# Causal masking of the attention row-maxima pass moved from TensorE to VectorE

A Trainium2 kernel in raw Bass, reviewed for correctness before it was run.

## The reference

~~~python
import numpy as np
import jax
import jax.numpy as jnp
def _softmax(x, axis=-1):
    return jax.nn.softmax(x, axis=axis)
def _gelu(x):
    return jax.nn.gelu(x, approximate=True)
def _silu(x):
    return jax.nn.silu(x)
def _sigmoid(x):
    return jax.nn.sigmoid(x)
def _layernorm(x, axis=-1, eps=1e-05):
    m = jnp.mean(x, axis=axis, keepdims=True)
    v = jnp.var(x, axis=axis, keepdims=True)
    return (x - m) / jnp.sqrt(v + eps)
def _scatter_add(tgt, idx, src, axis=0):
    return tgt.at[idx].add(src)
def _segment_sum(src, seg, n):
    return jax.ops.segment_sum(src, seg, n)
kernel_name = 'mk_adaln_d1_jaxref_r4_6dfda8'
def setup_inputs(seed: int=0):
    np.random.seed(seed)
    _w = jnp.asarray
    def _L0_attn_setup():
        import jax, jax.numpy as jnp
        import numpy as np
        N_HEADS = 16
        EMBED = 256
        HEAD = EMBED // N_HEADS
        key = jax.random.key(seed)
        k1, k2, k3, k4, k5 = jax.random.split(key, 5)
        x = jax.random.normal(k1, (2, 512, EMBED), dtype=jnp.float32)
        s_in = 1.0 / np.sqrt(EMBED)
        W_qkv = jax.random.uniform(k2, (3 * EMBED, EMBED), minval=-s_in, maxval=s_in, dtype=jnp.float32)
        b_qkv = jax.random.uniform(k3, (3 * EMBED,), minval=-s_in, maxval=s_in, dtype=jnp.float32)
        W_out = jax.random.uniform(k4, (EMBED, EMBED), minval=-s_in, maxval=s_in, dtype=jnp.float32)
        b_out = jax.random.uniform(k5, (EMBED,), minval=-s_in, maxval=s_in, dtype=jnp.float32)
        return {'x': x, 'W_qkv': W_qkv, 'b_qkv': b_qkv, 'W_out': W_out, 'b_out': b_out}
    _L0_attn_in = _L0_attn_setup()
    def _L0_ffn_setup():
        import jax, jax.numpy as jnp
        import numpy as np
        B, S, D, H = (8, 256, 256, 1024)
        E, R = (3, 8)
        SCALING = 1.0 / R
        def _mole(x, W, b, A, Bm, Rw):
            gates = jax.nn.softmax(jnp.einsum('bsd,de->bse', x, Rw), axis=-1)
            base = jnp.einsum('bsd,dh->bsh', x, W) + b
            z = jnp.einsum('bsd,edr->ebsr', x, A)
            zg = z * jnp.transpose(gates, (2, 0, 1))[..., None]
            lora = jnp.einsum('ebsr,erh->bsh', zg, Bm)
            return base + SCALING * lora
        key = jax.random.key(seed)
        ks = jax.random.split(key, 12)
        s = lambda k, shape, scale: jax.random.normal(k, shape, dtype=jnp.float32) * scale
        return {'x': s(ks[0], (B, S, D), 1.0), 'W1': s(ks[1], (D, H), D ** (-0.5)), 'b1': jnp.zeros((H,), jnp.float32), 'A1': s(ks[2], (E, D, R), D ** (-0.5)), 'B1': s(ks[3], (E, R, H), 0.0) + s(ks[4], (E, R, H), R ** (-0.5)), 'R1': s(ks[5], (D, E), D ** (-0.5)), 'W2': s(ks[6], (H, D), H ** (-0.5)), 'b2': jnp.zeros((D,), jnp.float32), 'A2': s(ks[7], (E, H, R), H ** (-0.5)), 'B2': s(ks[8], (E, R, D), R ** (-0.5)), 'R2': s(ks[9], (H, E), H ** (-0.5))}
    _L0_ffn_in = _L0_ffn_setup()
    _L0_c = _w((lambda *s: np.random.randn(*s).astype(np.float32) * 0.05)(2, 256))
    _L0_wmod = _w((lambda *s: np.random.randn(*s).astype(np.float32) * 0.05)(256, 6 * 256) * 256 ** (-0.5))
    _d = {'L0_attn_x': _L0_attn_in['x'], 'L0_attn_W_qkv': _L0_attn_in['W_qkv'], 'L0_attn_b_qkv': _L0_attn_in['b_qkv'], 'L0_attn_W_out': _L0_attn_in['W_out'], 'L0_attn_b_out': _L0_attn_in['b_out'], 'L0_ffn_W1': _L0_ffn_in['W1'], 'L0_ffn_b1': _L0_ffn_in['b1'], 'L0_ffn_A1': _L0_ffn_in['A1'], 'L0_ffn_B1': _L0_ffn_in['B1'], 'L0_ffn_R1': _L0_ffn_in['R1'], 'L0_ffn_W2': _L0_ffn_in['W2'], 'L0_ffn_b2': _L0_ffn_in['b2'], 'L0_ffn_A2': _L0_ffn_in['A2'], 'L0_ffn_B2': _L0_ffn_in['B2'], 'L0_ffn_R2': _L0_ffn_in['R2'], 'L0_c': _L0_c, 'L0_wmod': _L0_wmod}
    _x0 = _d['L0_attn_x']
    _d['L0_attn_x'] = jax.random.normal(jax.random.fold_in(jax.random.key(seed), 1), (2, 2048, 256), dtype=_x0.dtype)
    del _x0
    return _d
def reference(L0_attn_x, L0_attn_W_qkv, L0_attn_b_qkv, L0_attn_W_out, L0_attn_b_out, L0_ffn_W1, L0_ffn_b1, L0_ffn_A1, L0_ffn_B1, L0_ffn_R1, L0_ffn_W2, L0_ffn_b2, L0_ffn_A2, L0_ffn_B2, L0_ffn_R2, L0_c, L0_wmod):
    def _L0_attn_ref(x, W_qkv, b_qkv, W_out, b_out):
        import jax, jax.numpy as jnp
        import numpy as np
        N_HEADS = 16
        EMBED = 256
        HEAD = EMBED // N_HEADS
        n, seq_len, _ = x.shape
        qkv = x @ W_qkv.T + b_qkv
        q, k, v = jnp.split(qkv, 3, axis=2)
        def heads(t):
            return t.reshape(n, seq_len, N_HEADS, HEAD).transpose(0, 2, 1, 3)
        q, k, v = (heads(q), heads(k), heads(v))
        logits = jnp.einsum('bhqd,bhkd->bhqk', q, k) / jnp.sqrt(jnp.float32(HEAD))
        causal = jnp.tril(jnp.ones((seq_len, seq_len), dtype=bool))
        logits = jnp.where(causal[None, None], logits, -jnp.inf)
        attn = jax.nn.softmax(logits, axis=-1)
        o = jnp.einsum('bhqk,bhkd->bhqd', attn, v)
        o = o.transpose(0, 2, 1, 3).reshape(n, seq_len, EMBED)
        return o @ W_out.T + b_out
    def _L0_ffn_ref(x, W1, b1, A1, B1, R1, W2, b2, A2, B2, R2):
        import jax, jax.numpy as jnp
        import numpy as np
        B, S, D, H = (8, 256, 256, 1024)
        E, R = (3, 8)
        SCALING = 1.0 / R
        def _mole(x, W, b, A, Bm, Rw):
            gates = jax.nn.softmax(jnp.einsum('bsd,de->bse', x, Rw), axis=-1)
            base = jnp.einsum('bsd,dh->bsh', x, W) + b
            z = jnp.einsum('bsd,edr->ebsr', x, A)
            zg = z * jnp.transpose(gates, (2, 0, 1))[..., None]
            lora = jnp.einsum('ebsr,erh->bsh', zg, Bm)
            return base + SCALING * lora
        h = _mole(x, W1, b1, A1, B1, R1)
        h = jax.nn.relu(h)
        return _mole(h, W2, b2, A2, B2, R2)
    x = L0_attn_x
    mod = (_silu(L0_c) @ L0_wmod).reshape(L0_c.shape[0], 6, 1, -1)
    sa, ca, ga, sb, cb, gb = (mod[:, 0], mod[:, 1], mod[:, 2], mod[:, 3], mod[:, 4], mod[:, 5])
    ga = (2 * (ga >= 0) - 1) * jnp.maximum(jnp.abs(ga), 0.25)
    gb = (2 * (gb >= 0) - 1) * jnp.maximum(jnp.abs(gb), 0.25)
    h = _layernorm(x, axis=-1) * (1 + ca) + sa
    x = x + ga * _L0_attn_ref(h, L0_attn_W_qkv, L0_attn_b_qkv, L0_attn_W_out, L0_attn_b_out)
    h = _layernorm(x, axis=-1) * (1 + cb) + sb
    x = x + gb * _L0_ffn_ref(h, L0_ffn_W1, L0_ffn_b1, L0_ffn_A1, L0_ffn_B1, L0_ffn_R1, L0_ffn_W2, L0_ffn_b2, L0_ffn_A2, L0_ffn_B2, L0_ffn_R2)
    return x
_drawn_inputs = setup_inputs
def setup_inputs(seed=0):
    import zlib
    import numpy as np
    out = dict(_drawn_inputs(seed))
    spreads = {'L0_ffn_b1': (0.0, 0.469), 'L0_ffn_b2': (0.0, 1.518)}
    factors = {'L0_attn_W_qkv': 8.0,
     'L0_attn_b_qkv': 8.0,
     'L0_attn_W_out': 6.946,
     'L0_attn_b_out': 27.97,
     'L0_ffn_A1': 3.677,
     'L0_ffn_B1': 3.716,
     'L0_ffn_R1': 7.047,
     'L0_ffn_A2': 3.802,
     'L0_ffn_B2': 3.921,
     'L0_ffn_R2': 6.618}
    for name, (base, spread) in spreads.items():
        noise = np.random.default_rng([zlib.crc32(name.encode()), seed]).standard_normal(out[name].shape)
        drawn = base * np.exp(spread * noise) if base else spread * noise
        out[name] = jnp.asarray(drawn.astype(out[name].dtype))
    for name, factor in factors.items():
        out[name] = (out[name] * factor).astype(out[name].dtype)
    return out
~~~

## The kernel before

This version passed the check below.

Parts that the change does not touch are left out, as marked.

~~~python
from contextlib import ExitStack
import concourse.bass as bass
from concourse import mybir
P = 128
F32 = mybir.dt.float32
F32R = mybir.dt.float32r
BF16 = mybir.dt.bfloat16
ALU = mybir.AluOpType
ACT = mybir.ActivationFunctionType
AX = mybir.AxisListType.X
B, S, D = 2, 2048, 256
NH, HD = 16, 16
FF = 1024
E, R = 3, 8
ER = E * R
ZC = ER + E
ZP = ZC + 1
LR = 96
KC, FC = D // P, FF // P
T = B * S
BLK = 512
TT = BLK // P
NBLK = T // BLK
EPS = 1e-5
NEG = -3.0e38
GH = 4
NG = B * NH // GH
NPART = 3
QK_ROWS = 6 * HD
ST_ROWS = QK_ROWS + NPART
NJ = S // BLK
KT = [(J, t) for J in range(NJ) for t in range(4 * (J + 1))]
NKT = len(KT)
P_BUFS, PV_LAG = 4, 2
LAST_OF_J = {n: KT[n][0] for n in range(NKT) if n + 1 == NKT or KT[n + 1][0] != KT[n][0]}
FIRST_OF_J = {n: KT[n][0] for n in range(NKT) if KT[n][1] == 0}
# ... lines 37 to 48 left out
MU = max_units()
NMU = len(MU)
LAST_MU = {w: MU[w][0] for w in range(NMU) if w + 1 == NMU or MU[w + 1][0] != MU[w][0]}
S_BUFS = 3
T_LAG = 3
# ... lines 54 to 60 left out
EV = max_events()
NEV = len(EV)
assert NEV % S_BUFS == 0
SLOTS_OF_TILE = 3
AHEAD = 69
TURN_EVENT = [EV.index(("turn", J)) for J in range(NJ)]
NEAR_UNITS = [J for J in range(NJ) if TURN_EVENT[J] < AHEAD]
OWN_UNITS = [J for J in range(NJ) if TURN_EVENT[J] >= AHEAD]
INVERT_AT = NMU // 4
# ... lines 70 to 72 left out
SLOTS = event_slots()
UNREAD = (24, 58, 40, 12)
def alone(eng):
    eng.nop(nofuse=True)
def start_at_one(eng, sems):
    for s in sems:
        eng.sem_inc(s, 1)
def until(eng, sem, count):
    if not (isinstance(count, int) and count <= 0):
        eng.wait_ge(sem, count + 1)
def batch_of(nc, pair):
    return nc.s_assert_within(pair >> 1, 0, B - 1,
                              skip_runtime_bounds_check_because="there are NBLK / 2 = 4 pairs, two of each batch")
def by_blocks(step):
    def run(eng):
# ... lines 88 to 90 left out
        step(NBLK - 2, 0, NBLK // 2 - 1, NBLK // 2 - 1, True)
        step(NBLK - 1, 1, NBLK // 2 - 1, None, False)
    return run
def build_program(nc, x, cT, wmod, wqkvT, bqkv, bv, woutT, bout, w1, b1, ar1, bl1, w2, b2, ar2, bl2, out):
    qk_parts = nc.dram_tensor("qk_parts", [2, NPART, D, T], BF16, kind="Internal").ap()
    o_rows = nc.dram_tensor("o_rows", [NH, HD, T], F32, kind="Internal").ap()
    rden_rows = nc.dram_tensor("rden_rows", [NH, T], F32, kind="Internal").ap()
    with ExitStack() as whole:
        def sb(ctx, name, shape, dt=F32):
            return ctx.enter_context(nc.sbuf_tensor(name, shape, dt))
        def sem(name):
            return whole.enter_context(nc.semaphore(name))
        ps = whole.enter_context(nc.psum_tensor("ps", [P, 8, BLK], F32))
        def pair_of(ctx, name, shape):
            return tuple(sb(ctx, f"{name}_{x}", shape, F32R) for x in ("hi", "lo"))
        w1_p = pair_of(whole, "w1", [P, KC, FF])
        w2_p = pair_of(whole, "w2", [P, FC, D + ZP])
        wout_p = pair_of(whole, "wout", [P, KC, D])
        ar1_p = pair_of(whole, "ar1", [P, KC, ZP])
        bl1_s = sb(whole, "bl1_s", [LR, FF], F32R)
        bl2_s = sb(whole, "bl2_s", [LR, D], F32R)
        b1_sb = sb(whole, "b1_sb", [P, FC])
        gates = sb(whole, "gates", [P, 2, B, D])
        bout_sb = sb(whole, "bout_sb", [P, D])
        b2_sb = sb(whole, "b2_sb", [P, D])
        boutg = sb(whole, "boutg", [P, B, D])
        b2g = sb(whole, "b2g", [P, B, D])
        mod = sb(whole, "mod", [P, B, 4, KC])
        ident = sb(whole, "ident", [P, P])
        ident_bf = sb(whole, "ident_bf", [P, P], BF16)
        mask_k = sb(whole, "mask_k", [P, P], BF16)
        mask_q = sb(whole, "mask_q", [P, P], BF16)
        den = sb(whole, "den", [P, 2, 64])
        rden = sb(whole, "rden", [P, 2, 64])
        v_scope = whole.enter_context(ExitStack())
        v_nat = sb(v_scope, "v_nat", [P, T // P, D])
        proj = ExitStack()
        wqkv_p = pair_of(proj, "wqkv", [P, KC, 3 * D])
        bq_sb = sb(proj, "bq_sb", [P, 2 * KC])
        bv_sb = sb(proj, "bv_sb", [P, D])
        xs1 = sb(proj, "xs1", [P, 2, TT, D])
        w1_full = sb(proj, "w1_full", [P, KC, FF])
        w2_full = sb(proj, "w2_full", [P, FC, D + ZP])
        xb_in = x.rearrange("(n t p) d -> n p t d", t=TT, p=P)
        w_loaded, padded_loaded, ffn_loaded, zeroed, highs = (
            sem(n) for n in ("w_loaded", "padded_loaded", "ffn_loaded", "zeroed", "highs"))
        w_in = [sem("c_in"), sem("wmod_in"), sem("wqkv_in")]
        cols_done, rows_done = sem("cols_done"), sem("rows_done")
        exp_c, dve0, pool0, act0 = sem("exp_c"), sem("dve0"), sem("pool0"), sem("act0")
        rden_stored = sem("rden_stored")
        x_in = [sem(f"x_in{q}") for q in range(2)]
        parts_stored = [sem(f"parts_stored{q}") for q in range(2)]
        ffn_high, ffn_low = sem("ffn_high"), sem("ffn_low")
# ... lines 144 to 161 left out
        with ExitStack() as tmp, nc.Block() as block:
# ... lines 163 to 166 left out
            ones = sb(tmp, "ones", [P, P])
            zeros = sb(tmp, "zeros", [P, P])
            wmod_sb = sb(tmp, "wmod_sb", [P, KC, 6 * D])
            wqkv_sb = sb(tmp, "wqkv_sb", [P, KC, 3 * D])
# ... lines 171 to 193 left out
            def _(sp):
                for n, (dst, src) in enumerate(loads):
                    sp.dma_start(dst, src).then_inc(w_in[n] if n < 3 else w_loaded, 16)
                start_at_one(sp, credited)
                for n in range(2):
                    sp.dma_start(xs1[:, n], xb_in[n]).then_inc(x_in[n], 16)
                sp.wait_ge(zeroed, 4)
                for dst, src in padded_loads:
                    sp.dma_start(dst, src).then_inc(padded_loaded, 16)
                for dst, src in ffn_loads:
                    sp.dma_start(dst, src).then_inc(ffn_loaded, 16)
            @block.gpsimd
            def _(pool):
                pool.memset(ones[:], 1.0).then_inc(pool0, 1)
                pool.memset(zeros[:], 0.0).then_inc(pool0, 1)
                pool.wait_ge(pool0, 2)
                for dst in (ident, ident_bf):
                    pool.affine_select(out=dst[:], in_=ones[:], compare_op=ALU.is_equal, fill=0.0, base=0,
                                       pattern=[[-1, P]], channel_multiplier=1).then_inc(pool0, 1)
                pool.affine_select(out=mask_k[:], in_=zeros[:], compare_op=ALU.is_ge, fill=NEG, base=0,
                                   pattern=[[1, P]], channel_multiplier=-1).then_inc(pool0, 1)
                pool.affine_select(out=mask_q[:], in_=zeros[:], compare_op=ALU.is_ge, fill=NEG, base=0,
                                   pattern=[[-1, P]], channel_multiplier=1).then_inc(pool0, 1)
            @block.scalar
            def _(act):
                act.wait_ge(w_in[0], 16)
                act.activation(ec[:], c_sb[:], ACT.Exp, scale=-1.0).then_inc(exp_c, 1)
                for n, (full, (hi, _)) in enumerate(splits):
                    if n == 0:
                        act.wait_ge(w_in[2], 16)
                    if n == 1:
                        act.wait_ge(w_loaded, 16 * (len(loads) - 3))
                    if n == 2:
                        act.wait_ge(padded_loaded, 16 * len(padded_loads))
                    act.copy(hi[:], full[:]).then_inc(highs, 1)
                for full, stack in ((bl1_sb, bl1_s), (bl2_sb, bl2_s)):
                    act.copy(stack[:], full[:]).then_inc(highs, 1)
            @block.tensor
            def _(pe):
                pe.wait_ge(dve0, 3)
                pe.wait_ge(w_in[1], 16)
                for v, i in enumerate((1, 0, 4, 3)):
                    for m in range(KC):
# ... lines 237 to 251 left out
            def _(dve):
# ... lines 253 to 260 left out
                dve.wait_ge(w_in[0], 16)
                link(dve.tensor_scalar(ec[:], ec[:], 1.0, None, ALU.add))
                link(dve.reciprocal(ec[:], ec[:]))
                link(dve.tensor_tensor(silu[:], c_sb[:], ec[:], ALU.mult))
                dve.wait_ge(pool0, 2)
                for k in range(KC):
                    for b in range(B):
# ... lines 268 to 273 left out
                for v in range(4):
                    link(dve.tensor_scalar(mod[:, :, v, :].rearrange("p b m -> p m b"), cols[:, v],
                                           1.0 - v % 2, None, ALU.add))
                for n, (full, (hi, lo)) in enumerate(splits):
                    dve.wait_ge(highs, n + 1)
# ... lines 279 to 286 left out
        PASSES = ((0, 0), (0, 1), (1, 0))
# ... lines 288 to 293 left out
        def statistics(dve, link, xs, stats, mv, var_done):
# ... lines 295 to 297 left out
            for t in range(TT - 1):
                link(dve.bn_aggr(mv[:, t, :], stats[:, t, :]), wait=False)
            dve.bn_aggr(mv[:, TT - 1, :], stats[:, TT - 1, :]).then_inc(var_done, 1)
        def standardise(dve, link, f, xs, mv, rstd, xhat, std_done, xhat_done, turned):
# ... lines 302 to 304 left out
            for t in range(TT):
                last = dve.tensor_scalar(xhat[:, t, :], xs[:, t, :], mv[:, t, 0:1], rstd[:, t:t + 1],
                                         ALU.subtract, ALU.mult)
                if t < TT - 1:
                    link(last, wait=False)
            last.then_inc(xhat_done, 1)
        LN_LINKS = TT + TT - 1 + 1 + TT - 1
        with ExitStack() as tmp, nc.Block() as block:
# ... lines 313 to 324 left out
            T_BANK, V_BANK, QK_BANK = 0, 2, 4
# ... lines 326 to 380 left out
            def _(act):
# ... lines 382 to 384 left out
                def modulate(f, p, fb):
                    b = batch_of(nc, fb)
                    for k in range(KC):
# ... lines 388 to 391 left out
                        for out in (hf[:, k, :], hT[0][:, p, k, :]):
                            act.activation(out, ps[:, T_BANK + k, :], ACT.Identity,
                                           bias=mod[:, bass.ds(b, 1), 1, k],
                                           scale=mod[:, bass.ds(b, 1), 0, k]).then_inc(h_out, 1)
                def step(n, q, nb, fb, front):
                    if front:
# ... lines 398 to 400 left out
                    for c in range(2 * KC):
# ... lines 402 to 404 left out
                        for out in (qkf[:, c, :], parts[:, q, 0, c, :]):
                            act.activation(out, ps[:, QK_BANK + c, :], ACT.Identity,
                                           bias=bq_sb[:, c:c + 1],
                                           scale=(HD ** -0.5 if c < KC else 1.0)).then_inc(qk_out, 1)
                act.wait_ge(eps_set, 1)
                root(0)
# ... lines 411 to 435 left out
            def _(dve):
                def linker(base):
                    count = [0]
                    def link(ins, wait=True):
                        count[0] += 1
                        ins.then_inc(dve1, 1)
                        if wait:
                            until(dve, dve1, base + count[0])
                    return link
                def normalise(f, p, xf):
# ... lines 446 to 453 left out
                def step(n, q, nb, fb, front):
# ... lines 455 to 464 left out
                    dve.tensor_tensor(v_nat[:, bass.ds(n * TT, TT), :],
                                      ps[:, V_BANK:V_BANK + 2, :].rearrange("p a (t d) -> p (a t) d", t=2),
                                      bv_sb[:].unsqueeze(1).broadcast_to((P, TT, D)), ALU.add).then_inc(v_out, 1)
                dve.memset(eps[:], EPS).then_inc(eps_set, 1)
                normalise(0, 0, 0)
# ... lines 470 to 473 left out
        k_in, q_in, m_in = ([[sem(f"{n}_in{c}{J}") for J in range(NJ)] for c in range(2)] for n in "kqm")
        st_done, exp_done, pv_done, max_mm, max_red = (
            sem(n) for n in ("st_done", "exp_done", "pv_done", "max_mm", "max_red"))
        m_parts, gated = sem("m_parts"), sem("gated")
        o_out, v_wide, rden_done, ones_set = sem("o_out"), sem("v_wide"), sem("rden_done"), sem("ones_set")
        o_stored = [sem(f"o_stored{q}") for q in range(2)]
        den_in = [sem(f"den_in{q}") for q in range(2)]
        dve2 = sem("dve2")
        K_DMAS, Q_DMAS, O_DMAS = 6, 6, GH
        def invert(dve, s, c):
            for q in range(2):
                dve.wait_ge(den_in[q], (s + 1) * 32 * O_DMAS)
            until(dve, rden_stored, s * 16 * NJ)
            dve.reciprocal(rden[:, c, :], den[:, c, :]).then_inc(rden_done, 1)
        def store_rden(sp, s, c, hs):
            sp.wait_ge(rden_done, s + 1)
            for J in range(NJ):
                sp.dma_start(rden_rows[bass.ds(hs * GH, GH), c * S + J * BLK:c * S + (J + 1) * BLK],
                             rden[32 * J:32 * J + 32, c, :]).then_inc(rden_stored, 16)
        with ExitStack() as tmp, nc.Block() as block:
            kst = [sb(tmp, f"kst{q}", [P, NJ, GH, BLK], BF16) for q in range(2)]
            qst = [sb(tmp, f"qst{q}", [P, NJ, GH, BLK], BF16) for q in range(2)]
            vw = sb(tmp, "vw", [P, 2, S // P, GH, 2 * HD])
            prob = sb(tmp, "prob", [P, P_BUFS, GH, BLK])
            mx = sb(tmp, "mx", [P, GH, 4, NJ])
            negm = sb(tmp, "negm", [P, 2, GH * 4])
            mparts = sb(tmp, "mparts", [P, NPART, GH * 4], BF16)
            mT = sb(tmp, "mT", [NPART * GH * 4, NJ, P], BF16)
            o_sb = sb(tmp, "o_sb", [P, 2, BLK])
            S_BANK, O_BANK = 4, 7
            def load_q(sp, g, hg, J):
                c = g % 2
                for row, a in enumerate((0, 0, 0, 1, 1, 2)):
                    src = qk_parts[0, a, bass.ds(hg * (GH * HD), GH * HD),
                                   c * S + J * BLK:c * S + (J + 1) * BLK].rearrange("(h r) t -> r h t", r=HD)
                    sp.dma_start(qst[c][row * HD:(row + 1) * HD, J],
                                 src).then_inc(q_in[c][J], 16)
            def load_k(sp, g, hg, J):
                c = g % 2
                for row, a in enumerate((0, 1, 2, 0, 1, 0)):
                    src = qk_parts[1, a, bass.ds(hg * (GH * HD), GH * HD),
                                   c * S + J * BLK:c * S + (J + 1) * BLK].rearrange("(h r) t -> r h t", r=HD)
                    sp.dma_start(kst[c][row * HD:(row + 1) * HD, J],
                                 src).then_inc(k_in[c][J], 16)
            def bound_gates(dve):
                count = [0]
                def link(ins):
# ... lines 521 to 524 left out
                for v in range(2):
                    gate = gates[:, v].rearrange("p b d -> p (b d)")
                    link(dve.tensor_scalar(sign, gate, 0.0, 2.0, ALU.is_ge, ALU.mult))
                    link(dve.scalar_tensor_tensor(out=size, in0=gate, scalar=-1.0, in1=gate,
                                                  op0=ALU.mult, op1=ALU.max))
                    link(dve.tensor_scalar(size, size, 0.25, None, ALU.max))
                    link(dve.scalar_tensor_tensor(out=gate, in0=sign, scalar=-1.0, in1=size,
                                                  op0=ALU.add, op1=ALU.mult))
                for v, (bias, out) in enumerate(((bout_sb, boutg), (b2_sb, b2g))):
                    for b in range(B):
                        link(dve.tensor_tensor(out[:, b], bias[:], gates[:, v, b], ALU.mult))
            def load_maxima(sp, s, c, J):
                sp.wait_ge(max_red, s * NEV + TURN_EVENT[J] + 1)
                for a in range(NPART):
                    sp.dma_start(qst[c][QK_ROWS + a:QK_ROWS + a + 1, J],
                                 mT[a * 16:(a + 1) * 16, J, :]).then_inc(m_in[c][J], 16)
            def store_out(sp, s, c, hs, J):
# ... lines 542 to 551 left out
            def sync_step(sp, s, c, hs, nxt, far):
                def queries(J):
                    if far:
                        sp.wait_ge(st_done, s * 2 * NKT + 2 * (1 + max(n for n in range(NKT) if KT[n][0] == J)))
                        load_q(sp, c, hs + 1, J)
                load_maxima(sp, s, c, OWN_UNITS[0])
# ... lines 558 to 567 left out
                for J in NEAR_UNITS[1:]:
                    if nxt:
                        load_maxima(sp, s + 1, 1 - c, J)
                if not (isinstance(s, int) and s == 0):
                    store_rden(sp, s - 1, 1 - c, hs - 1 + c)
                if far:
                    sp.wait_ge(st_done, (s + 1) * 2 * NKT)
                    for j in range(NJ):
                        load_k(sp, c, hs + 1, j)
                    load_q(sp, c, hs + 1, NJ - 1)
                store_out(sp, s, c, hs, NJ - 1)
            def tensor_step(pe, s, c, hs, cur, nxt):
                def event(g, gc, gh, e):
                    kind, w = EV[e]
                    bank = S_BANK + e % S_BUFS
                    if not (isinstance(g, int) and g == 0 and e < S_BUFS):
                        pe.wait_ge(max_red, g * NEV + e - S_BUFS + 1)
                    if kind == "turn":
                        pe.wait_ge(m_parts, g * NJ + w + 1)
                        alone(pe)
                        pe.transpose(ps[0:NPART * 16, bank, 0:P // 2].bitcast(BF16),
                                     mparts[:].rearrange("p a x -> p (a x)"), ident_bf[:]).then_inc(max_mm, 1)
                        return
                    J, i, h0, nh, cb, width, diagonal = MU[w]
                    if w == 0 or MU[w - 1][0] != J:
                        pe.wait_ge(q_in[gc][J], loads(gh, Q_DMAS))
                        pe.wait_ge(k_in[gc][J], loads(gh, K_DMAS))
                    for h in range(nh):
                        at = ps[:, bank, h * width:(h + 1) * width]
                        last = pe.matmul(at, qst[gc][0:QK_ROWS, J, h0 + h, i % 4 * P:(i % 4 + 1) * P],
                                         kst[gc][0:QK_ROWS, cb, h0 + h, 0:width], start=True, stop=not diagonal)
                        if diagonal:
                            last = pe.matmul(at[:, width - P:width], ident_bf[:], mask_q[:],
                                             start=False, stop=True)
                    last.then_inc(max_mm, 1)
                def maxima(slot):
                    for e in SLOTS[slot]:
                        if AHEAD + e < NEV:
                            event(s, c, hs, AHEAD + e)
                        elif nxt:
                            event(s + 1, 1 - c, hs + c, AHEAD + e - NEV)
                def logits(n, pair):
                    J, t = KT[n]
                    u = 2 * n + pair
                    skip = max(0, t - 4 * J) * P
                    width = BLK - skip
                    if isinstance(s, int) and s == 0 and u == 0:
                        pe.wait_ge(ones_set, 2)
                    if n in FIRST_OF_J and pair == 0:
                        pe.wait_ge(m_in[c][J], loads(hs, NPART))
                    if not (isinstance(s, int) and s == 0 and u < 2):
                        pe.wait_ge(exp_done, s * 2 * NKT + u - 1)
                    for h in range(2 * pair, 2 * pair + 2):
                        last = pe.matmul(ps[:, h, 0:width], kst[c][0:ST_ROWS, t // 4, h, t % 4 * P:(t % 4 + 1) * P],
                                         qst[c][0:ST_ROWS, J, h, skip:BLK],
                                         start=True, stop=(t < 4 * J))
                        if t >= 4 * J:
                            last = pe.matmul(ps[:, h, 0:P], ident_bf[:], mask_k[:], start=False, stop=True)
                    last.then_inc(st_done, 1)
                def values(n, s, c):
                    J, t = KT[n]
                    skip = max(0, t - 4 * J) * P
                    pe.wait_ge(exp_done, s * 2 * NKT + 2 * n + 2)
                    if n == 0:
                        pe.wait_ge(v_wide, s + 1)
                    if n in FIRST_OF_J and not (isinstance(s, int) and s == 0 and J == 0):
                        pe.wait_ge(o_out, s * NJ + J)
                    for h in range(GH):
# ... lines 636 to 638 left out
                    last.then_inc(pv_done, 1)
                if not cur:
                    for e in range(AHEAD):
                        event(s + 1, 1 - c, hs + c, e)
                    return
                for n in range(NKT):
                    logits(n, 0)
                    maxima(SLOTS_OF_TILE * n)
                    if n >= PV_LAG:
                        values(n - PV_LAG, s, c)
                    elif not (isinstance(s, int) and s == 0):
                        values(NKT + n - PV_LAG, s - 1, 1 - c)
                    maxima(SLOTS_OF_TILE * n + 1)
                    logits(n, 1)
                    maxima(SLOTS_OF_TILE * n + 2)
                if not nxt:
                    for n in range(NKT - PV_LAG, NKT):
                        values(n, s, c)
                    for _ in range(UNREAD[0]):
                        pe.matmul(ps[:, 0, :], ident_bf[0:QK_ROWS], kst[c][0:QK_ROWS, 0, 0, :], start=True, stop=True)
            def scalar_step(act, s, c, last_step):
                def copy_out(J, s):
                    act.wait_ge(pv_done, s * NKT + 1 + max(n for n in range(NKT) if KT[n][0] == J))
                    if J >= 2:
                        act.wait_ge(o_stored[J % 2], s * 32 * O_DMAS + 16 * O_DMAS)
                        act.wait_ge(den_in[J % 2], s * 32 * O_DMAS + 16 * O_DMAS)
                    elif not (isinstance(s, int) and s == 0):
                        act.wait_ge(o_stored[J % 2], s * 32 * O_DMAS)
                        act.wait_ge(den_in[J % 2], s * 32 * O_DMAS)
                    act.copy(o_sb[:, J % 2, :], ps[:, O_BANK, :]).then_inc(o_out, 1)
                for n in range(NKT):
                    J, t = KT[n]
                    width = BLK - max(0, t - 4 * J) * P
                    if not (isinstance(s, int) and s == 0 and n < P_BUFS):
                        act.wait_ge(pv_done, s * NKT + n - P_BUFS + 1)
                    for pair in range(2):
                        act.wait_ge(st_done, s * 2 * NKT + 2 * n + pair + 1)
                        act.activation(prob[:, n % P_BUFS, 2 * pair:2 * pair + 2, 0:width],
                                       ps[:, 2 * pair:2 * pair + 2, 0:width], ACT.Exp).then_inc(exp_done, 1)
                        if pair == 0 and n - PV_LAG in LAST_OF_J:
                            copy_out(LAST_OF_J[n - PV_LAG], s)
                        if pair == 0 and n == PV_LAG - 1 and not (isinstance(s, int) and s == 0):
                            copy_out(NJ - 1, s - 1)
                if last_step:
                    copy_out(NJ - 1, s)
            def vector_step(dve, s, c, hs, cur, nxt):
# ... lines 685 to 689 left out
                    ins.then_inc(dve2, 1)
                    dve.wait_ge(dve2, g * per_s + count[0])
                def make_parts(J):
                    m = negm[:, 0, :]
                    link(dve.tensor_reduce(m.rearrange("p (h i) -> p h i", i=4), mx[:, :, :, 0:J + 1],
                                           AX, ALU.max, negate=True))
                    link(dve.tensor_copy(mparts[:, 0, :], m))
                    link(dve.tensor_tensor(negm[:, 1, :], m, mparts[:, 0, :], ALU.subtract))
                    link(dve.tensor_copy(mparts[:, 1, :], negm[:, 1, :]))
                    dve.tensor_tensor(mparts[:, 2, :], negm[:, 1, :], mparts[:, 1, :],
                                      ALU.subtract).then_inc(m_parts, 1)
                def copy_parts(J, bank):
                    if not (isinstance(g, int) and g == 0):
                        dve.wait_ge(m_in[c][J], loads(hs, NPART))
                    dve.tensor_copy(mT[:, J, :], ps[0:NPART * 16, bank, 0:P // 2].bitcast(BF16)
                                    ).then_inc(max_red, 1)
                if nxt:
                    for e in range(NEV):
                        kind, w = EV[e]
                        bank = S_BANK + e % S_BUFS
                        dve.wait_ge(max_mm, g * NEV + e + 1)
                        if kind == "turn":
                            copy_parts(w, bank)
                            continue
                        J, i, h0, nh, cb, width, _ = MU[w]
                        dve.tensor_reduce(mx[:, h0:h0 + nh, i % 4, cb],
                                          ps[:, bank, 0:nh * width].rearrange("p (h x) -> p h x", h=nh),
                                          AX, ALU.max).then_inc(max_red, 1)
                        if w in LAST_MU:
                            dve.wait_ge(max_red, g * NEV + e + 1)
                            make_parts(LAST_MU[w])
                        if w == INVERT_AT and not (isinstance(s, int) and s <= 0):
                            invert(dve, s - 1, 1 - c)
                    assert count[0] == per_s
            def loads(hs, dmas):
                return (hs + 1) * 16 * dmas
            def over_steps(eng, step):
                step(0, 0, 0, True)
                with eng.Fori(0, (NG - 2) // 2) as k:
                    step(k * 2 + 1, 1, k, True)
                    step(k * 2 + 2, 0, k + 1, True)
                step(NG - 1, 1, NG // 2 - 1, False)
            @block.sync
            def _(sp):
                for J in range(NJ):
                    load_q(sp, 0, 0, J)
                    load_k(sp, 0, 0, J)
                for J in NEAR_UNITS:
                    load_maxima(sp, 0, 0, J)
# ... lines 739 to 745 left out
                sync_step(sp, NG - 3, 1, NG // 2 - 2, True, True)
                sync_step(sp, NG - 2, 0, NG // 2 - 1, True, False)
                sync_step(sp, NG - 1, 1, NG // 2 - 1, False, False)
                until(sp, rden_stored, 16 * NJ * (NG - 1))
                for q in range(2):
                    sp.wait_ge(o_stored[q], 16 * O_DMAS * NJ // 2 * NG)
                    sp.wait_ge(den_in[q], 16 * O_DMAS * NJ // 2 * NG)
            @block.tensor
            def _(pe):
                tensor_step(pe, -1, 1, -1, False, True)
                over_steps(pe, lambda s, c, hs, nxt: tensor_step(pe, s, c, hs, True, nxt))
            @block.scalar
            def _(act):
                over_steps(act, lambda s, c, hs, nxt: scalar_step(act, s, c, not nxt))
            @block.vector
            def _(dve):
                vector_step(dve, -1, 1, -1, False, True)
                over_steps(dve, lambda s, c, hs, nxt: vector_step(dve, s, c, hs, True, nxt))
                bound_gates(dve)
                invert(dve, NG - 2, 0)
            @block.gpsimd
            def _(pool):
                for q in range(2):
                    pool.memset(kst[q][QK_ROWS:ST_ROWS], 1.0).then_inc(ones_set, 1)
                pool.wait_ge(ones_set, 2)
                pool.memset(vw[:, :, :, :, HD:].rearrange("p c t h d -> p (c t h) d"), 1.0).then_inc(pool0, 1)
                pool.wait_ge(pool0, 7)
                def widen(s, c, hs):
                    if not (isinstance(s, int) and s < 2):
                        pool.wait_ge(pv_done, (s - 1) * NKT)
                    nt = S // P
                    pool.tensor_copy(vw[:, c, :, :, 0:HD],
                                     v_nat[:, c * nt:(c + 1) * nt, bass.ds(hs * (GH * HD), GH * HD)]
                                     .rearrange("p t (h d) -> p t h d", d=HD)).then_inc(v_wide, 1)
                widen(0, 0, 0)
                widen(1, 1, 0)
                with pool.Fori(0, (NG - 2) // 2) as k:
                    widen(k * 2 + 2, 0, k + 1)
                    widen(k * 2 + 3, 1, k + 1)
        v_scope.close()
        out_b = out.rearrange("(n t p) d -> n p t d", t=TT, p=P)
        o_feat = o_rows.rearrange("h r t -> (h r) t")
        with ExitStack() as tmp, nc.Block() as block:
            xs = sb(tmp, "xs2", [P, 2, TT, D])
            o_raw = sb(tmp, "o_raw", [P, 2, KC, BLK])
            rd = sb(tmp, "rd", [P, 2, KC, BLK])
            oT = pair_of(tmp, "oT", [P, KC, BLK])
            x1 = sb(tmp, "x1", [P, 2, TT, D])
# ... lines 794 to 803 left out
            HRING = 4
# ... lines 805 to 814 left out
            Y_BANK, T_BANK, H_BANK = 0, 4, 6
            def by_steps(step):
                def run(eng):
                    step(0, 0, 0, 0, False, True)
                    with eng.Fori(0, (NBLK - 2) // 2) as k:
                        step(k * 2 + 1, 1, k, k + 1, True, True)
                        step(k * 2 + 2, 0, k + 1, k + 1, True, True)
                    step(NBLK - 1, 1, NBLK // 2 - 1, None, True, False)
                return run
            @block.sync
# ... lines 825 to 855 left out
            def _(pool):
# ... lines 857 to 860 left out
                def biases(f, p, fb):
# ... lines 862 to 864 left out
                    pool.tensor_tensor(xs[:, p], xs[:, p], boutg[:, bass.ds(b, 1), :].broadcast_to((P, TT, D)),
                                       ALU.add).then_inc(xbias_done, 1)
                    until(pool, x1_done, f + 1)
                    until(pool, y_done, f - 1)
                    alone(pool)
                    pool.tensor_tensor(x1b[:, p], x1[:, p], b2g[:, bass.ds(b, 1), :].broadcast_to((P, TT, D)),
                                       ALU.add).then_inc(x1b_done, 1)
                def base_y(n, q):
                    until(pool, y_gated, n + 1)
                    until(pool, x1b_done, n + 1)
                    alone(pool)
                    pool.tensor_tensor(y[:, q], y[:, q], x1b[:, q], ALU.add).then_inc(y_based, 1)
                def step(n, q, nb, fb, back, front):
                    if front:
# ... lines 879 to 888 left out
            def _(pe):
# ... lines 890 to 924 left out
                def hidden_low_rank(q, m):
                    pe.matmul(ps[:, H_BANK + m % 2, :], bl1_s[:, m * P:(m + 1) * P], zgT1[:, q, :],
                              start=False, stop=True).then_inc(f1_done, 1)
                def down(n, t):
                    order = [(0, b, m) for m in range(FC) for b in range(2)] + [(1, 0, m) for m in range(FC)]
# ... lines 930 to 983 left out
            def _(act):
# ... lines 985 to 991 left out
                def modulate(f, p, fb):
                    b = batch_of(nc, fb)
                    for k in range(KC):
# ... lines 995 to 997 left out
                        for out in (hf[:, k, :], hT[0][:, p, k, :]):
                            act.activation(out, ps[:, T_BANK + k, :], ACT.Identity,
                                           bias=mod[:, bass.ds(b, 1), 3, k],
                                           scale=mod[:, bass.ds(b, 1), 2, k]).then_inc(h2_out, 1)
                def exponentials(n, sub, exp_done):
                    until(act, sub, n + 1)
# ... lines 1004 to 1048 left out
            def _(dve):
                X1_LINKS, ROUTE_LINKS, Y_LINKS = 1, 7, 1
                FRONT, REST = X1_LINKS + LN_LINKS + ROUTE_LINKS, ROUTE_LINKS + Y_LINKS
# ... lines 1052 to 1060 left out
                def residual(f, p, fb):
# ... lines 1062 to 1067 left out
                    until(dve, xbias_done, f + 1)
                    dve.tensor_tensor(x1[:, p], x1[:, p], xs[:, p], ALU.add).then_inc(x1_done, 1)
                    until(dve, x1_done, f + 1)
                    statistics(dve, link, x1[:, p], stats, mv, var2)
# ... lines 1072 to 1117 left out
                def result(n, q, pair):
# ... lines 1119 to 1122 left out
                    until(dve, y_based, n + 1)
                    dve.tensor_tensor(y[:, q], y[:, q], y_low[:], ALU.add).then_inc(y_done, 1)
                def step(n, q, nb, fb, back, front):
                    base[0], made[0] = n * (FRONT + REST) + (FRONT - REST if back else FRONT), 0
# ... lines 1127 to 1161 left out
_NAMES = ["x", "cT", "wmod", "wqkvT", "bqkv", "bv", "woutT", "bout", "w1", "b1", "ar1", "bl1", "w2", "b2",
          "ar2", "bl2"]
def kernel(**inputs):
# ... lines 1165 to 1180 left out
    for name in _NAMES:
        arr = np.ascontiguousarray(laid[name])
        arrays[f"in_{name}"] = arr
        args.append(nc.dram_tensor(f"in_{name}", arr.shape, mybir.dt.from_np(arr.dtype), kind="ExternalInput").ap())
    args.append(nc.dram_tensor("out", (T, D), F32, kind="ExternalOutput").ap())
# ... lines 1186 to 1189 left out
~~~

## The change

The row-maximum pass used to add the causal mask to each diagonal logits block with an extra identity-times-mask matmul. This version drops that matmul and lets VectorE add the mask while it reduces, using one `tensor_tensor_reduce` per head with `op0=ALU.add` and `op1=ALU.max`. `mask_q` grows to `BLK` columns, zeros followed by the triangle, so that its last `width` columns fit every diagonal width. TensorE gets shorter, and off-diagonal units keep a plain `tensor_reduce`.

~~~diff
--- before.py
+++ after.py
@@ -118,9 +118,9 @@
         mod = sb(whole, "mod", [P, B, 4, KC])
         ident = sb(whole, "ident", [P, P])
         ident_bf = sb(whole, "ident_bf", [P, P], BF16)
         mask_k = sb(whole, "mask_k", [P, P], BF16)
-        mask_q = sb(whole, "mask_q", [P, P], BF16)
+        mask_q = sb(whole, "mask_q", [P, BLK], BF16)
         den = sb(whole, "den", [P, 2, 64])
         rden = sb(whole, "rden", [P, 2, 64])
         v_scope = whole.enter_context(ExitStack())
         v_nat = sb(v_scope, "v_nat", [P, T // P, D])
@@ -211,9 +211,10 @@
                     pool.affine_select(out=dst[:], in_=ones[:], compare_op=ALU.is_equal, fill=0.0, base=0,
                                        pattern=[[-1, P]], channel_multiplier=1).then_inc(pool0, 1)
                 pool.affine_select(out=mask_k[:], in_=zeros[:], compare_op=ALU.is_ge, fill=NEG, base=0,
                                    pattern=[[1, P]], channel_multiplier=-1).then_inc(pool0, 1)
-                pool.affine_select(out=mask_q[:], in_=zeros[:], compare_op=ALU.is_ge, fill=NEG, base=0,
+                pool.memset(mask_q[:, 0:BLK - P], 0.0).then_inc(pool0, 1)
+                pool.affine_select(out=mask_q[:, BLK - P:], in_=zeros[:], compare_op=ALU.is_ge, fill=NEG, base=0,
                                    pattern=[[-1, P]], channel_multiplier=1).then_inc(pool0, 1)
             @block.scalar
             def _(act):
                 act.wait_ge(w_in[0], 16)
@@ -495,8 +496,9 @@
             qst = [sb(tmp, f"qst{q}", [P, NJ, GH, BLK], BF16) for q in range(2)]
             vw = sb(tmp, "vw", [P, 2, S // P, GH, 2 * HD])
             prob = sb(tmp, "prob", [P, P_BUFS, GH, BLK])
             mx = sb(tmp, "mx", [P, GH, 4, NJ])
+            masked = sb(tmp, "masked", [P, BLK])
             negm = sb(tmp, "negm", [P, 2, GH * 4])
             mparts = sb(tmp, "mparts", [P, NPART, GH * 4], BF16)
             mT = sb(tmp, "mT", [NPART * GH * 4, NJ, P], BF16)
             o_sb = sb(tmp, "o_sb", [P, 2, BLK])
@@ -587,19 +589,16 @@
                         alone(pe)
                         pe.transpose(ps[0:NPART * 16, bank, 0:P // 2].bitcast(BF16),
                                      mparts[:].rearrange("p a x -> p (a x)"), ident_bf[:]).then_inc(max_mm, 1)
                         return
-                    J, i, h0, nh, cb, width, diagonal = MU[w]
+                    J, i, h0, nh, cb, width, _ = MU[w]
                     if w == 0 or MU[w - 1][0] != J:
                         pe.wait_ge(q_in[gc][J], loads(gh, Q_DMAS))
                         pe.wait_ge(k_in[gc][J], loads(gh, K_DMAS))
                     for h in range(nh):
                         at = ps[:, bank, h * width:(h + 1) * width]
                         last = pe.matmul(at, qst[gc][0:QK_ROWS, J, h0 + h, i % 4 * P:(i % 4 + 1) * P],
-                                         kst[gc][0:QK_ROWS, cb, h0 + h, 0:width], start=True, stop=not diagonal)
-                        if diagonal:
-                            last = pe.matmul(at[:, width - P:width], ident_bf[:], mask_q[:],
-                                             start=False, stop=True)
+                                         kst[gc][0:QK_ROWS, cb, h0 + h, 0:width], start=True, stop=True)
                     last.then_inc(max_mm, 1)
                 def maxima(slot):
                     for e in SLOTS[slot]:
                         if AHEAD + e < NEV:
@@ -707,15 +706,24 @@
                     for e in range(NEV):
                         kind, w = EV[e]
                         bank = S_BANK + e % S_BUFS
                         dve.wait_ge(max_mm, g * NEV + e + 1)
+                        if kind == "logits" and MU[w][6]:
+                            alone(dve)
                         if kind == "turn":
                             copy_parts(w, bank)
                             continue
-                        J, i, h0, nh, cb, width, _ = MU[w]
-                        dve.tensor_reduce(mx[:, h0:h0 + nh, i % 4, cb],
-                                          ps[:, bank, 0:nh * width].rearrange("p (h x) -> p h x", h=nh),
-                                          AX, ALU.max).then_inc(max_red, 1)
+                        J, i, h0, nh, cb, width, diagonal = MU[w]
+                        if diagonal:
+                            for h in range(nh):
+                                last = dve.tensor_tensor_reduce(
+                                    out=masked[:, 0:width], in0=ps[:, bank, h * width:(h + 1) * width],
+                                    in1=mask_q[:, BLK - width:], scale=1.0, scalar=NEG, op0=ALU.add, op1=ALU.max,
+                                    accum_out=mx[:, h0 + h, i % 4, cb:cb + 1])
+                            last.then_inc(max_red, 1)
+                        else:
+                            dve.tensor_reduce(mx[:, h0, i % 4, cb:cb + 1], ps[:, bank, 0:width], AX,
+                                              ALU.max).then_inc(max_red, 1)
                         if w in LAST_MU:
                             dve.wait_ge(max_red, g * NEV + e + 1)
                             make_parts(LAST_MU[w])
                         if w == INVERT_AT and not (isinstance(s, int) and s <= 0):
@@ -768,9 +776,9 @@
                 for q in range(2):
                     pool.memset(kst[q][QK_ROWS:ST_ROWS], 1.0).then_inc(ones_set, 1)
                 pool.wait_ge(ones_set, 2)
                 pool.memset(vw[:, :, :, :, HD:].rearrange("p c t h d -> p (c t h) d"), 1.0).then_inc(pool0, 1)
-                pool.wait_ge(pool0, 7)
+                pool.wait_ge(pool0, 8)
                 def widen(s, c, hs):
                     if not (isinstance(s, int) and s < 2):
                         pool.wait_ge(pv_done, (s - 1) * NKT)
                     nt = S // P
~~~

## The check

The check is the build for the chip, then a run in the instruction-level simulator with its race detector on. The run must end, and the outputs must be finite and agree with the reference within bounds. The ways it can end:

A. it passes
B. a data race: two accesses to the same memory (SBUF, PSUM or DRAM) that nothing orders, a PSUM bank conflict among them
C. a semaphore race: a wait that different increments can meet, or an increment or clear that is not ordered with a wait and can change what the wait sees
D. deadlock or hang: instructions wait on each other for ever, whether the build finds the cycle, the simulator stops, or the run times out
E. NaN or inf turns up in an output or on the way
F. wrong values: finite, but they differ from the reference by more than the check allows
G. a read of memory that was never written or still holds another tile's data, or an access out of bounds
H. the build refuses the kernel: no space, an operand or instruction that the hardware rules do not allow, or a check of the builder such as low-precision accumulation
I. the chip stops the program with an error

## The review, before the run

**Shape of the units.** The old code packed `nh` heads of `width` columns in one 512-column bank. Diagonal widths 128, 256, 384 and 512 give nh = 4, 2, 1, 1, so 1+2+4+4 = 11 units per J. Off-diagonal units are 512 wide with nh = 1, 16J per J. The total is 96+44 = 140 units plus 4 turns = 144, which agrees with `assert NEV % S_BUFS == 0`. The new off-diagonal branch, which drops `nh`, is therefore correct. The diagonal branch covers `h0 + h` for every h, so `make_parts` finds every `mx` cell it reads written.

**Mask contents.** The memset fills columns 0..383 and the `affine_select` fills 384..511, so the two are disjoint and nothing is left unwritten. `mask_q[:, BLK - width:]` puts the triangle on the last 128 columns, where `at[:, width - P:width]` had it. Rows are queries in both versions, so the orientation is unchanged. The Block boundary separates these writes from phase three.

**pool0.** Two memsets, two identities, `mask_k`, the new memset and `mask_q` make 7. The `vw` memset makes 8, matching `wait_ge(pool0, 8)`. `dve.wait_ge(pool0, 2)` still names the first two.

**max_mm and max_red.** There is still one increment per event: `last.then_inc(max_red, 1)` sits after the head loop. PE reuses a bank after `max_red >= g*NEV + e - S_BUFS + 1`. The earlier heads carry no increment and rely on VectorE finishing in order. `statistics` and `standardise` appear to rely on the same thing, since `var_done` and `xhat_done` are raised only by the last of four instructions. `make_parts` waits on `max_red` for event e before it reads `mx`. `dve2` and `per_s` count only `link` calls, so they do not change.

**masked.** Only VectorE writes it and nobody reads it. Consecutive heads and consecutive diagonal events overwrite it with no wait between them. This is a write after a write on one in-order engine, with no stale value for anyone to consume. PE does the same with its `UNREAD` matmuls into `ps[:, 0, :]`. A detector that demands a semaphore between same-engine VectorE writes would object here.

**SBUF space.** The whole-scope tensors come to 57,632 bytes per partition with the wider mask. `v_nat` adds 32,768. Phase three is 32,768 each for `kst`, `qst` and `prob`, 16,384 for `vw`, 4,096 for `o_sb`, 2,048 for `masked` and 1,504 for the small tiles, or 122,336. The sum is 212,736. The Trainium skill's SBUF page leaves 224 − 16, about 208 KiB usable, which is about 212,800. About 100 bytes remain, and a few small allocations in omitted lines could use them. The other phases grow by only 768 bytes.

**Operands.** Only `in0` is in PSUM, so the limit of one PSUM tensor input in the skill's PSUM page holds. `in1` is bf16 in SBUF, and `out` and `accum_out` are fp32. `accum_out` is [P, 1].

**The nop.** `alone(dve)` keeps the wait off the two-input instruction. It depends on unit events being tagged `"logits"` in the omitted `max_events`. If the tag differs, the nop disappears but the wait still precedes the read.

**Numerics.** −3.0e38 is finite in bf16, and adding a logit to it does not overflow. The max starts at `NEG`, and every row has an unmasked column. The maxima match the old ones.

**PE.** Each logits matmul is now its own group, `start=True, stop=True`. No group stays open while another head starts in the same bank.

Least trust goes to the SBUF margin together with the unsynchronised reuse of `masked`.

Chances: A 56%, B 17%, C 1%, D 2%, E 2%, F 4%, G 2%, H 15%, I 1%.

Forecast: A

## The result

The version failed with a data race.

~~~text
RaceCondition: Single-core race (core 0)
WRITE(masked) without proper synchronization with prior op WRITE(masked) which is DVE instruction #161, but this WRITE is only synchronized with DVE instructions through #160.
Prior Instruction I-8072 : DVE TENSOR_TENSOR_REDUCE_ADD_MAX out=[dt.float32@masked_set:[[512, 128], [1, 128]], dt.float32@mx_set:[[64, 128], [1, 1]]] in=[dt.float32@ps_set+2048:[[4096, 128], [1, 128]], dt.bfloat16@mask_q_set+384:[[512, 128], [1, 128]], -300000000000000000000000000000000000000, 1] isa_opcode=174 verify=True op_name=TENSOR_TENSOR_REDUCE_ADD_MAX rd1_en=True subdim=0 shape=CustomDveShape.TTSS imm2=0.0 row=1 perf_max=0 stateful=False 
Current Instruction I-8073 : DVE TENSOR_TENSOR_REDUCE_ADD_MAX out=[dt.float32@masked_set:[[512, 128], [1, 128]], dt.float32@mx_set+16:[[64, 128], [1, 1]]] in=[dt.float32@ps_set+2176:[[4096, 128], [1, 128]], dt.bfloat16@mask_q_set+384:[[512, 128], [1, 128]], -300000000000000000000000000000000000000, 1] isa_opcode=174 verify=True op_name=TENSOR_TENSOR_REDUCE_ADD_MAX rd1_en=True subdim=0 shape=CustomDveShape.TTSS imm2=0.0 row=1 perf_max=0 stateful=False 
~~~

## The repair

A later version passed the same check. Against the failing version:

~~~diff
--- before.py
+++ after.py
@@ -491,19 +491,18 @@
             for J in range(NJ):
                 sp.dma_start(rden_rows[bass.ds(hs * GH, GH), c * S + J * BLK:c * S + (J + 1) * BLK],
                              rden[32 * J:32 * J + 32, c, :]).then_inc(rden_stored, 16)
         with ExitStack() as tmp, nc.Block() as block:
             kst = [sb(tmp, f"kst{q}", [P, NJ, GH, BLK], BF16) for q in range(2)]
             qst = [sb(tmp, f"qst{q}", [P, NJ, GH, BLK], BF16) for q in range(2)]
             vw = sb(tmp, "vw", [P, 2, S // P, GH, 2 * HD])
             prob = sb(tmp, "prob", [P, P_BUFS, GH, BLK])
             mx = sb(tmp, "mx", [P, GH, 4, NJ])
-            masked = sb(tmp, "masked", [P, BLK])
             negm = sb(tmp, "negm", [P, 2, GH * 4])
             mparts = sb(tmp, "mparts", [P, NPART, GH * 4], BF16)
             mT = sb(tmp, "mT", [NPART * GH * 4, NJ, P], BF16)
             o_sb = sb(tmp, "o_sb", [P, 2, BLK])
             S_BANK, O_BANK = 4, 7
             def load_q(sp, g, hg, J):
                 c = g % 2
                 for row, a in enumerate((0, 0, 0, 1, 1, 2)):
                     src = qk_parts[0, a, bass.ds(hg * (GH * HD), GH * HD),
@@ -710,19 +709,19 @@
                         if kind == "logits" and MU[w][6]:
                             alone(dve)
                         if kind == "turn":
                             copy_parts(w, bank)
                             continue
                         J, i, h0, nh, cb, width, diagonal = MU[w]
                         if diagonal:
                             for h in range(nh):
                                 last = dve.tensor_tensor_reduce(
-                                    out=masked[:, 0:width], in0=ps[:, bank, h * width:(h + 1) * width],
+                                    out=ps[:, bank, h * width:(h + 1) * width], in0=ps[:, bank, h * width:(h + 1) * width],
                                     in1=mask_q[:, BLK - width:], scale=1.0, scalar=NEG, op0=ALU.add, op1=ALU.max,
                                     accum_out=mx[:, h0 + h, i % 4, cb:cb + 1])
                             last.then_inc(max_red, 1)
                         else:
                             dve.tensor_reduce(mx[:, h0, i % 4, cb:cb + 1], ps[:, bank, 0:width], AX,
                                               ALU.max).then_inc(max_red, 1)
                         if w in LAST_MU:
                             dve.wait_ge(max_red, g * NEV + e + 1)
                             make_parts(LAST_MU[w])
~~~

## Which parts matter

Each of these was run through the same check:

- only the part of the repair at lines 719 to 719 (from `out=masked[:, 0:width], in0=ps[:, bank, h * width:(h + 1) * width],`) of the failing version: passed the check

## Why

**The fault.** In the diagonal branch the head loop gives every head the same destination, `out=masked[:, 0:width]`. The loop holds no wait, and only the last head carries an increment (`last.then_inc(max_red, 1)`). For `nh` above 1, two consecutive VectorE instructions write the same bytes and no semaphore stands between them.

**How the message comes about.** The addresses show which instructions collided. Both read PSUM through a 128-column view with the mask at `+384`, which is `BLK - width` for width 128. The first reads `ps_set+2048`, bank 4, and puts its maximum at `mx_set` offset 0. The second reads `ps_set+2176`, 128 columns further in the same bank, and puts its maximum at `mx_set+16`. `mx` is `[P, GH, 4, NJ]`, so one head is 4 × 4 = 16 elements. These are heads 0 and 1 of one unit.

Their PSUM inputs and maxima are disjoint, and the mask is only read. Only `masked`, columns 0 to 127, is written by both. The checker had the second write ordered behind VectorE instructions through #160, and the first was #161, its immediate predecessor.

**The same hole between events.** VectorE starts event e after `dve.wait_ge(max_mm, g * NEV + e + 1)`. PE issued that event after `pe.wait_ge(max_red, g * NEV + e - S_BUFS + 1)`. With `S_BUFS = 3` this proves only events up to e − 3 finished. A diagonal event at e − 1 or e − 2 can then have written `masked` with nothing ordering that write before event e's, unless the `max_red` wait before `make_parts` falls between. The run stopped at the head-to-head pair, so this second collision is not run.

**The repair.** The line that decides is `out=ps[:, bank, h * width:(h + 1) * width]`. Run alone, with `masked` still allocated, it passed the check. The result that nobody reads now goes back over the logits it came from.

- Heads of one unit own disjoint columns.
- Neighbouring events own different banks.
- A bank returns only after the chain `max_red` → PE → `max_mm`.
- PE refills it with `start=True` matmuls, or at a turn with a transpose. By the Trainium skill's PSUM page, a bf16 transpose overwrites, a VectorE write does not change the written-bits, and an fp32 write to PSUM is allowed.

This is a cure rather than a silenced report: no two heads of a unit share a destination any more, and reuse of a bank is ordered by the handshake that was already there.

Deleting `masked = sb(tmp, "masked", [P, BLK])` has nothing to do with the race. It only returns 2,048 bytes per partition. The single-line run also shows that SBUF space with `masked` allocated was no obstacle.

The wider `mask_q`, the count `pool0` 8, the split into two reduction branches, the single-matmul groups on PE and `alone(dve)` all remain in the version that passed, so none of them is at fault.

**What stays open.** The text does not say what instruction #160 is, nor which pass over the steps raised the report. Keeping `masked` and adding waits should also work, but one wait between heads would not be enough. A diagonal event that comes one or two events after another, with no `make_parts` wait between, needs one at its start too, by the e − 3 count above. That is not run.

## On a chip

By the code, no wrong value would follow from this race on a chip: nothing reads `masked`, and each head's maximum goes to its own element of `mx`, so the order of the two writes cannot matter. On that reading only the checker objects; nothing shown measures two back-to-back VectorE writes to the same bytes on silicon.

## The review in hindsight

The review named the cause and chose another letter. It wrote that consecutive heads and events overwrite `masked` "with no wait between them" and that a detector wanting a semaphore between VectorE writes "would object here". It then gave B 17% and forecast A.

The step that went wrong is the conclusion drawn from "This is a write after a write on one in-order engine, with no stale value for anyone to consume. PE does the same with its `UNREAD` matmuls". It assumed that what the checker accepts from TensorE into PSUM also holds for VectorE into SBUF. It also leaned on the absence of a reader, though the check asks whether the accesses are ordered.

The kept VectorE code pointed the other way. In `standardise`, `link(last, wait=False)` is used only where each t writes its own `xhat[:, t, :]`, and `bn_aggr` likewise writes its own `mv[:, t, :]`. The `link` of `vector_step` follows every instruction passed to it with `dve.wait_ge(dve2, g * per_s + count[0])`. The printed VectorE code of the first passing version shows no pair of writes to the same bytes that plainly lacks a wait between, though some of the waits would lie in omitted lines.

The counts of `max_red`, `max_mm` and `pool0`, the mask layout and the unit shapes fit the printed code and the passing repair. The SBUF margin that the review distrusted was shown to be sufficient by the single-line run.

## What to carry to other kernels

When a fused instruction must write a full-size result that nobody wants, treat that scratch buffer as a real destination: two VectorE instructions that write it with no wait or explicit drain between them are a race to this checker, reader or not. Check whether each instruction in flight has a destination that the existing handshake already protects, and count how many events back the nearest wait really reaches. The block it has just consumed is a candidate; check first that nothing else still reads that block and that the engine may write that memory in that dtype. Freedom from waits that passes for TensorE writes into PSUM, or for disjoint VectorE outputs, does not carry over to overlapping VectorE writes.
